# A change to a kernel

A Trainium2 kernel in raw Bass. Each change is traced through the code before it is run; then its result is given, and at the end why.

## The inputs

From the reference program:

~~~python
kernel_name = 'mk_conv_seq_d1_conv_nchw256_r4_8aa79f'
~~~

The reference program's inputs, by name, type and shape:

~~~text
x: float32 [16, 64, 16, 16]
L0_conv_norm1_g: float32 [64]
L0_conv_norm1_b: float32 [64]
L0_conv_in_w: float32 [192, 64]
L0_conv_in_b: float32 [192]
L0_conv_out_w: float32 [64, 64]
L0_conv_out_b: float32 [64]
L0_conv_proj_w: float32 [64, 64]
L0_conv_proj_b: float32 [64]
L0_conv_norm2_g: float32 [64]
L0_conv_norm2_b: float32 [64]
L0_conv_fc1_w: float32 [256, 64]
L0_conv_fc1_b: float32 [256]
L0_conv_fc2_w: float32 [64, 256]
L0_conv_fc2_b: float32 [64]
~~~

## The kernel

This version passes the check below.

~~~python
from contextlib import ExitStack
import numpy as np
import concourse.bass as bass
from concourse import mybir
F32 = mybir.dt.float32
F32R = mybir.dt.float32r
ALU = mybir.AluOpType
ACT = mybir.ActivationFunctionType
AX = mybir.AxisListType
B, C, HH, WW = 16, 64, 16, 16
WIN, SHIFT = 8, 4
HEADS = 8
D = C // HEADS
HIDDEN = 4 * C
EPS = 1e-6
P = 128
TOK = HH * WW
TILES = B // 2
L = WIN * WIN
BLK = TOK // P
GRP = BLK * 2
SLOTS = 4
RG = SLOTS * D
M2 = HIDDEN // P
STEP = 2 * TOK
STEPS = TILES // 2
ALL = TILES * TOK
QB = 4
VB = 5
AHEAD = 3
NV = 10
B1, BQK, QS, BV, OUTB, PROJB, B2, FC2B, FC1B = 0, 1, 2, 3, 4, 5, 6, 7, 8
E_VEC = 0
E_SEL = E_VEC + NV
E_SPREAD = E_SEL + 8
E_ONES = E_SPREAD + 16
E_SLOT = E_ONES + 2
E_ROW = E_SLOT + SLOTS
E_G1 = E_ROW + 2
E_IN = E_G1 + 2
EARLY = E_IN + 3 * C
LATE = HIDDEN + M2 * C + 2 * P + C
def swin_block_kernel(nc, x_tok_d, x_ch_d, early_d, ident_d, late_d, out_d):
    ctx = ExitStack()
    with ctx:
        def sb(name, shape, dtype=F32):
            return ctx.enter_context(nc.sbuf_tensor(name, shape, dtype))
        def bank(name, n=1):
            return ctx.enter_context(nc.psum_tensor(name, [P, n, 512], F32))
        def sem(name):
            return ctx.enter_context(nc.semaphore(name))
        x_tok = sb("x_tok", [P, ALL])
        x_ch = sb("x_ch", [P, ALL])
        early = sb("early", [P, EARLY])
        ident_sb = sb("ident_sb", [P, P])
        ident = ident_sb[:]
        late = sb("late", [P, LATE])
        vec = early[:, E_VEC:E_VEC + NV]
        sel8 = early[:, E_SEL:E_SEL + 8]
        spread16 = early[:, E_SPREAD:E_SPREAD + 16]
        ones2 = early[:, E_ONES:E_ONES + 2]
        slot_mask = early[:, E_SLOT:E_SLOT + SLOTS]
        row_mask = early[:, E_ROW:E_ROW + 2]
        g1 = early[:, E_G1:E_G1 + 1]
        g2 = early[:, E_G1 + 1:E_G1 + 2]
        w_in_t = early[:, E_IN:EARLY]
        w_fc1_t = late[:, 0:HIDDEN]
        w_fc2_t = late[:, HIDDEN:HIDDEN + M2 * C]
        w_v_x = late[0:C, HIDDEN + M2 * C:HIDDEN + M2 * C + P]
        out_w_x = late[0:C, HIDDEN + M2 * C + P:HIDDEN + M2 * C + 2 * P]
        proj_w_t = late[0:C, HIDDEN + M2 * C + 2 * P:LATE]
        mean_w = sb("mean_w", [C, P])
        w_scaled = sb("w_scaled", [P, 3 * C])
        w_qkv = sb("w_qkv", [P, 3 * C])
        b_qk = sb("b_qk", [P, 1])
        b_v = sb("b_v", [P, 1])
        w_out = sb("w_out", [P, 2, C])
        b_out = sb("b_out", [P, 1])
        w_fc1_s = sb("w_fc1_s", [P, HIDDEN])
        w_fc1 = sb("w_fc1", [P, HIDDEN])
        b_fc1 = sb("b_fc1", [P, M2])
        minus_sel = sb("minus_sel", [P, 4, 2, L], F32R)
        zeros = sb("zeros", [P, P])
        stats1 = sb("stats1", [P, 2, GRP, 6])
        mv1 = sb("mv1", [P, 2, GRP, 2])
        var1 = sb("var1", [P, 2, GRP])
        rstd1 = sb("rstd1", [P, 2, GRP])
        minus_half = sb("minus_half", [P, GRP])
        xhat = sb("xhat", [P, 2, TOK])
        xn = sb("xn", [P, 2, TOK])
        qk = sb("qk", [P, QB, 2, TOK])
        masked = sb("masked", [P, QB, SLOTS, 2, TOK])
        vz = sb("vz", [P, VB, 2, BLK, HEADS, 4 * D])
        row_max = sb("row_max", [P, 32])
        max_t = sb("max_t", [P, 32])
        max_x = sb("max_x", [P, 2, 512], F32R)
        probs = sb("probs", [P, 2, 1024])
        sums = sb("sums", [P, 16, 32])
        recip = sb("recip", [P, 16, 2])
        attn_tok = sb("attn_tok", [P, 16, 16])
        attn = sb("attn", [P, TOK])
        y_all = sb("y_all", [P, ALL])
        y_sq = sb("y_sq", [P, TOK])
        y_mean = sb("y_mean", [P, BLK, 2])
        y_msq = sb("y_msq", [P, BLK, 2])
        y_var = sb("y_var", [P, BLK, 2])
        rstd2 = sb("rstd2", [P, 2, BLK, 2])
        z_all = sb("z_all", [P, ALL])
        hidden = sb("hidden", [P, 2, M2, 2, STEP])
        result = sb("result", [P, 2, STEP])
        ps_s = bank("ps_s", 2)
        ps_t = bank("ps_t", 2)
        ps_m = bank("ps_m", 2)
        ps_u = bank("ps_u")
        ps_o = bank("ps_o")
        early_loaded = sem("early_loaded")
        ident_loaded = sem("ident_loaded")
        late_loaded = sem("late_loaded")
        xch_loaded = sem("xch_loaded")
        zeros_set = sem("zeros_set")
        half_set = sem("half_set")
        mean_w_set = sem("mean_w_set")
        masked_zeroed = [sem(f"masked_zeroed{i}") for i in range(QB)]
        vz_zeroed = sem("vz_zeroed")
        vz_zeroed_act = sem("vz_zeroed_act")
        vz_zeroed_dve = sem("vz_zeroed_dve")
        vz_set = sem("vz_set")
        bias_product_done = sem("bias_product_done")
        b_qk_made = sem("b_qk_made")
        w_in_scaled = sem("w_in_scaled")
        w_in_mean_done = sem("w_in_mean_done")
        w_qkv_made = sem("w_qkv_made")
        minus_sel_made = sem("minus_sel_made")
        late_products_done = sem("late_products_done")
        late_weights_made = sem("late_weights_made")
        w_fc1_scaled = sem("w_fc1_scaled")
        w_fc1_mean_done = sem("w_fc1_mean_done")
        w_fc1_made = sem("w_fc1_made")
        x_stats_done = sem("x_stats_done")
        x_moments_done = sem("x_moments_done")
        x_var_done = sem("x_var_done")
        x_rstd_done = sem("x_rstd_done")
        x_scaled = sem("x_scaled")
        x_transposed = sem("x_transposed")
        xn_copied = sem("xn_copied")
        qk_projected = sem("qk_projected")
        v_projected = sem("v_projected")
        qk_first_copied = sem("qk_first_copied")
        qk_copied = sem("qk_copied")
        v_copied = sem("v_copied")
        k_masked_dve = sem("k_masked_dve")
        k_masked_act = sem("k_masked_act")
        k_masked = [sem(f"k_masked{i}") for i in range(QB)]
        q_masked = [sem(f"q_masked{i}") for i in range(QB)]
        scores_done = sem("scores_done")
        max_found = sem("max_found")
        max_transposed = sem("max_transposed")
        max_spread = sem("max_spread")
        scores_shifted = sem("scores_shifted")
        probs_done = sem("probs_done")
        values_weighed = sem("values_weighed")
        sums_transposed = sem("sums_transposed")
        recip_done = sem("recip_done")
        attn_scaled = sem("attn_scaled")
        attn_done = sem("attn_done")
        out_projected = sem("out_projected")
        y_done = sem("y_done")
        y_squared = sem("y_squared")
        y_summed = sem("y_summed")
        y_mean_done = sem("y_mean_done")
        y_msq_done = sem("y_msq_done")
        y_var_done = sem("y_var_done")
        y_rstd_done = sem("y_rstd_done")
        y_rstd_spread = sem("y_rstd_spread")
        z_done = sem("z_done")
        fc1_done = sem("fc1_done")
        gelu_done = sem("gelu_done")
        fc2_done = sem("fc2_done")
        result_done = sem("result_done")
        xtok_loaded = [sem(f"xtok_loaded{i}") for i in range(4)]
        stored = [sem(f"stored{s}") for s in range(STEPS)]
        XTOK = [(0, 1), (1, 2), (2, 4), (4, 8)]
        def xtok_load(k):
            return next(i for i, (a, b) in enumerate(XTOK) if a <= k < b)
        def tile_ok(k):
            return 0 <= k < TILES
        def tokens(k):
            return slice(k * TOK, (k + 1) * TOK)
        def score_bank(k, w):
            return ps_t if k == 0 and w == 1 else ps_s
        def store_parts(s):
            return [(0, STEP // 2), (STEP // 2, STEP)] if s == STEPS - 1 else [(0, STEP)]
        def spread_bank(k):
            if k < TILES - 3:
                return ps_m[:, 1, :]
            return (ps_m, ps_u, ps_o)[k - TILES + 3][:, 0, :]
        def fc1_bank(s, m):
            return (ps_s, ps_t, ps_m)[(2 * s + m) % 3]
        def fc2_bank(s, a=0):
            return ps_o if s == 2 else ps_m if a else ps_u
        block = ctx.enter_context(nc.Block())
        @block.sync
        def _(sp):
            def mask_heads(k, dst, src, done, heads=SLOTS):
                b = k % QB
                sp.wait_ge(qk_copied, k + 1)
                if k < QB:
                    sp.wait_ge(masked_zeroed[k], 1)
                else:
                    sp.wait_ge(scores_shifted, 2 * (k - QB) + 2)
                for h in range(heads):
                    sp.dma_start(masked[dst + h:dst + C:SLOTS, b, h], qk[src + h:src + C:SLOTS, b]).then_inc(done, 16)
            for i, (a, b) in enumerate(XTOK[:2]):
                sp.dma_start(x_tok[:, a * TOK:b * TOK], x_tok_d[:, a * TOK:b * TOK]).then_inc(xtok_loaded[i], 16)
            mask_heads(0, C, 0, q_masked[0])
            for k in range(1, TILES):
                mask_heads(k, 0, C, k_masked[k % QB], 2 if k == 1 else SLOTS)
                mask_heads(k, C, 0, q_masked[k % QB])
            for s in range(STEPS):
                for i, (a, b) in enumerate(store_parts(s)):
                    sp.wait_ge(result_done, s + 1 + i)
                    sp.dma_start(out_d[:, s * STEP + a:s * STEP + b], result[:, s % 2, a:b]).then_inc(stored[s], 16)
            for s in range(STEPS):
                sp.wait_ge(stored[s], 16 * len(store_parts(s)))
        @block.tensor
        def _(pe):
            def warm_up(products, ps=ps_t):
                for _ in range(products):
                    nc.tensor.matmul(ps[:, 0, 0:P], zeros[:], zeros[:], start=True, stop=True)
            def x_transpose(k):
                pe.wait_ge(x_scaled, k + 1)
                if k == 0:
                    pe.wait_ge(ident_loaded, 16)
                if k >= 1:
                    pe.wait_ge(v_copied, 2 * k)
                for n in range(BLK):
                    ins = nc.tensor.transpose(ps_m[:, 0, n * P:(n + 1) * P],
                                              xhat[:, k % 2, n * P:(n + 1) * P], ident)
                ins.then_inc(x_transposed, 1)
            def project_qk(k):
                pe.wait_ge(xn_copied, k + 1)
                if k >= 2 * AHEAD + 1:
                    pe.wait_ge(z_done, k - 2 * AHEAD)
                for w in range(2):
                    r = slice(C * w, C * w + C)
                    for s in range(2):
                        ins = nc.tensor.matmul(ps_m[C * s:C * s + C, w, 0:TOK], w_qkv[r, C * s:C * s + C],
                                               xn[r, k % 2, :], start=True, stop=True, tile_position=(C * w, C * s))
                ins.then_inc(qk_projected, 1)
            def project_v(k):
                if k == 0:
                    pe.wait_ge(qk_copied, 1)
                for n in range(BLK):
                    for w in range(2):
                        r = slice(C * w, C * w + C)
                        for u in range(2):
                            t = slice((2 * n + u) * L, (2 * n + u + 1) * L)
                            ins = nc.tensor.matmul(ps_m[C * u:C * u + C, w, TOK + n * C:TOK + (n + 1) * C],
                                                   xn[r, k % 2, t], w_qkv[r, 2 * C:3 * C],
                                                   start=True, stop=True, tile_position=(C * w, C * u))
                ins.then_inc(v_projected, 1)
            def project_qkv(k):
                project_qk(k)
                project_v(k)
            def score_unit(ps, base, stationary, k, w, n, g, u):
                b = k % QB
                r = base + RG * g
                t = slice((2 * n + u) * L, (2 * n + u + 1) * L)
                return nc.tensor.matmul(ps[L * u:L * u + L, g, n * TOK:(n + 1) * TOK], qk[r:r + RG, b, w, t],
                                        masked[r:r + RG, b, :, w, t], start=(n == 0), stop=True,
                                        skip_group_check=True, tile_position=(r, L * u))
            def scores_ready(k, w):
                if k == 0:
                    pe.wait_ge(k_masked_dve, w + 1)
                    pe.wait_ge(k_masked_act, w + 1)
                elif w == 0:
                    pe.wait_ge(k_masked[k % QB], 64 * (k // QB) + (0, 32, 64, 64)[k % QB])
                if k == 1 and w == 0:
                    pe.wait_ge(k_masked_dve, 3)
                if k >= 1:
                    pe.wait_ge(max_found, 2 * k + w)
            def scores_t_ready(k, w):
                if w == 0:
                    pe.wait_ge(q_masked[k % QB], 64 * (k // QB) + 64)
                if k + w == 0:
                    pe.wait_ge(max_found, 2)
                if k + w >= 1:
                    pe.wait_ge(probs_done, 2 * k + w)
            def scores(k, w):
                scores_ready(k, w)
                for n in range(BLK):
                    for g in range(2):
                        for u in range(2):
                            ins = score_unit(score_bank(k, w), 0, qk, k, w, n, g, u)
                ins.then_inc(scores_done, 1)
            def scores_both(k, w, j, v):
                scores_ready(k, w)
                scores_t_ready(j, v)
                for n in range(BLK):
                    for g in range(2):
                        for u in range(2):
                            ins = score_unit(ps_s, 0, qk, k, w, n, g, u)
                    if n == BLK - 1:
                        ins.then_inc(scores_done, 1)
                    for g in range(2):
                        for u in range(2):
                            score_unit(ps_t, C, qk, j, v, n, g, u)
            def scores_t(j, w):
                scores_t_ready(j, w)
                for n in range(BLK):
                    for g in range(2):
                        for u in range(2):
                            score_unit(ps_t, C, qk, j, w, n, g, u)
            def shift_scores(k, w):
                if w == 0:
                    pe.wait_ge(max_spread, k + 1)
                if k + w == 0:
                    pe.wait_ge(minus_sel_made, 1)
                for g in range(2):
                    ins = nc.tensor.matmul(ps_t[:, g, :], minus_sel[:, 2 * w + g].rearrange("q u j -> q (u j)"),
                                           max_x[:, k % 2, :], start=False, stop=True, skip_group_check=True)
                ins.then_inc(scores_shifted, 1)
            def weigh_values(k, w):
                pe.wait_ge(probs_done, 2 * k + w + 1)
                if w == 0:
                    pe.wait_ge(v_copied, 2 * k + 2)
                    if k >= 1:
                        pe.wait_ge(sums_transposed, k)
                    if k in (0, VB - 1):
                        pe.wait_ge(vz_set, 4 if k else 2)
                u5 = ps_u[:, 0, :].rearrange("q (w n e g i) -> q w n e g i", w=2, n=BLK, e=2, g=2)
                for g in range(2):
                    for n in range(BLK):
                        for h in range(SLOTS):
                            c = ((g * BLK + n) * SLOTS + h) * L
                            ins = nc.tensor.matmul(u5[32 * h:32 * h + 32, w, n, :, g, :],
                                                   vz[:, k % VB, w, n, SLOTS * g + h, :], probs[:, w, c:c + L],
                                                   start=True, stop=True, tile_position=(0, 32 * h))
                ins.then_inc(values_weighed, 1)
            def project_out(k):
                pe.wait_ge(attn_done, k + 1)
                if k == 0:
                    pe.wait_ge(late_weights_made, 6)
                    pe.wait_ge(w_fc1_made, 1)
                if k >= 1:
                    pe.wait_ge(y_var_done, k)
                o4 = ps_o[:, 0, 0:TOK].rearrange("q (n u i) -> q n u i", n=BLK, u=2)
                for u in range(2):
                    for j in range(4):
                        w, c = j // 2, 32 * (j % 2)
                        ins = nc.tensor.matmul(o4[32 * j:32 * j + 32, :, u, :], w_out[:, u, c:c + 32],
                                               attn[:, w * P:(w + 1) * P], start=True, stop=True, tile_position=(0, 32 * j))
                ins.then_inc(out_projected, 1)
            def y_sum(k):
                pe.wait_ge(y_done, k + 1)
                pe.wait_ge(y_squared, k + 1)
                for n in range(BLK):
                    for s in range(2):
                        for j in range(4):
                            c = n * P + 32 * j
                            src = y_sq[:, c:c + 32] if s else y_all[:, k * TOK + c:k * TOK + c + 32]
                            ins = nc.tensor.matmul(ps_o[32 * j:32 * j + 32, 0, 4 * n + 2 * s:4 * n + 2 * s + 2], src, ones2,
                                                   start=True, stop=True, tile_position=(0, 32 * j))
                ins.then_inc(y_summed, 1)
            def y_spread(k):
                pe.wait_ge(y_rstd_done, k + 1)
                if k < TILES - 3:
                    pe.wait_ge(v_copied, 2 * min(k + 2 * AHEAD + 1, TILES))
                elif k == TILES - 2:
                    pe.wait_ge(sums_transposed, TILES)
                elif k == TILES - 1:
                    pe.wait_ge(y_var_done, TILES)
                for n in range(BLK):
                    for j in range(4):
                        ins = nc.tensor.matmul(spread_bank(k)[32 * j:32 * j + 32, n * P:(n + 1) * P],
                                               rstd2[:, k % 2, n, j // 2:j // 2 + 1].to_broadcast([P, 32]), ident,
                                               start=True, stop=True, tile_position=(0, 32 * j))
                ins.then_inc(y_rstd_spread, 1)
            def fc1(s, m):
                i = 2 * s + m
                pe.wait_ge(z_done, max(2 * s + 2, TILES - 2 if i == 2 else 0))
                if i == 0:
                    pe.wait_ge(w_fc1_made, 1)
                if i == 1:
                    pe.wait_ge(probs_done, 2 * TILES)
                if i >= 3:
                    pe.wait_ge(gelu_done, i - 2)
                for w in range(2):
                    r = slice(C * w, C * w + C)
                    ins = nc.tensor.matmul(fc1_bank(s, m)[:, w, :], w_fc1[r, m * P:(m + 1) * P],
                                           z_all[r, s * STEP:(s + 1) * STEP],
                                           start=True, stop=True, tile_position=(C * w, 0))
                ins.then_inc(fc1_done, 1)
            def fc2(s):
                pe.wait_ge(gelu_done, 2 * s + 2)
                if s == 0:
                    pe.wait_ge(z_done, TILES - 1)
                if s == 1:
                    pe.wait_ge(result_done, 1)
                if s == STEPS - 1:
                    pe.wait_ge(result_done, 2)
                for a, b in store_parts(s):
                    for m in range(M2):
                        for w in range(2):
                            ins = nc.tensor.matmul(fc2_bank(s, a)[C * w:C * w + C, 0, a:b], w_fc2_t[:, m * C:(m + 1) * C],
                                                   hidden[:, s % 2, m, w, a:b], start=(m == 0), stop=(m == M2 - 1),
                                                   tile_position=(0, C * w), skip_group_check=True)
                    ins.then_inc(fc2_done, 1)
            def late_products():
                pe.wait_ge(late_loaded, 16)
                pe.wait_ge(b_qk_made, 1)
                nc.tensor.matmul(ps_o[:, 0, 0:C], out_w_x, proj_w_t, start=True, stop=True)
                for w in range(2):
                    nc.tensor.matmul(ps_o[C * w:C * w + C, 0, C:C + 1], proj_w_t, vec[0:C, OUTB:OUTB + 1],
                                     start=True, stop=True)
                for m in range(M2):
                    nc.tensor.matmul(ps_o[:, 0, C + 1 + m:C + 2 + m], w_fc1_t[0:C, m * P:(m + 1) * P],
                                     vec[0:C, B2:B2 + 1], start=True, stop=True)
                nc.tensor.matmul(ps_o[:, 0, C + 3:C + 4], w_v_x, vec[0:C, B1:B1 + 1],
                                 start=True, stop=True).then_inc(late_products_done, 1)
            def fc1_mean():
                pe.wait_ge(w_fc1_scaled, 1)
                nc.tensor.matmul(ps_o[:, 0, TOK:2 * TOK], mean_w[:], w_fc1_s[0:C, :],
                                 start=True, stop=True).then_inc(w_fc1_mean_done, 1)
            def bias_of_v():
                pe.wait_ge(late_weights_made, 5)
                for w in range(2):
                    ins = nc.tensor.matmul(ps_o[C * w:C * w + C, 0, C + 4:C + 5], w_out[:, 0, :], b_v[:],
                                           start=True, stop=True)
                ins.then_inc(late_products_done, 1)
            def first_slot():
                scores_t(0, 0)
                shift_scores(0, 0)
                x_transpose(2)
                warm_up(2, ps_u)
                project_qkv(2)
                late_products()
                warm_up(2, ps_u)
                scores_both(1, 0, 0, 1)
                shift_scores(0, 1)
                x_transpose(3)
                weigh_values(0, 0)
                scores(1, 1)
                project_qkv(3)
                fc1_mean()
                bias_of_v()
            def slot(t):
                more = tile_ok(t + 1)
                if more:
                    scores_both(t + 1, 0, t, 0)
                else:
                    scores_t(t, 0)
                if t == 1:
                    x_transpose(AHEAD + 1)
                shift_scores(t, 0)
                if t == 1:
                    weigh_values(0, 1)
                if tile_ok(t + AHEAD):
                    project_qkv(t + AHEAD)
                if t >= 2:
                    weigh_values(t - 1, 1)
                    y_sum(t - 2)
                if more:
                    scores_both(t + 1, 1, t, 1)
                else:
                    scores_t(t, 1)
                shift_scores(t, 1)
                if tile_ok(t + AHEAD + 1):
                    x_transpose(t + AHEAD + 1)
                weigh_values(t, 0)
                if not more:
                    fc1(0, 0)
                    weigh_values(t, 1)
                project_out(t - 1)
                if t >= AHEAD:
                    y_spread(t - AHEAD)
                if not more:
                    y_spread(TILES - 3)
            pe.wait_ge(zeros_set, 1)
            warm_up(8)
            pe.wait_ge(early_loaded, 16)
            nc.tensor.matmul(ps_o[:, 0, 0:1], w_in_t[0:C, 0:2 * C], vec[0:C, B1:B1 + 1],
                             start=True, stop=True).then_inc(bias_product_done, 1)
            warm_up(3)
            pe.wait_ge(mean_w_set, 1)
            pe.wait_ge(w_in_scaled, 1)
            nc.tensor.matmul(ps_u[:, 0, 0:3 * C], mean_w[:], w_scaled[0:C, :],
                             start=True, stop=True).then_inc(w_in_mean_done, 1)
            warm_up(1)
            x_transpose(0)
            warm_up(2)
            pe.wait_ge(w_qkv_made, 1)
            project_qk(0)
            warm_up(4)
            project_v(0)
            warm_up(2)
            scores(0, 0)
            x_transpose(1)
            scores(0, 1)
            project_qkv(1)
            warm_up(2, ps_u)
            first_slot()
            for t in range(1, TILES):
                slot(t)
            fc1(0, 1)
            y_sum(TILES - 2)
            fc1(1, 0)
            project_out(TILES - 1)
            fc1(1, 1)
            y_spread(TILES - 2)
            y_sum(TILES - 1)
            fc2(0)
            y_spread(TILES - 1)
            fc1(2, 0)
            fc1(2, 1)
            fc2(1)
            fc1(3, 0)
            fc1(3, 1)
            fc2(2)
            fc2(3)
        @block.vector
        def _(dve):
            def groups(ap):
                return ap.rearrange("q (n c) -> q n c", n=GRP)
            def ln1_stats(k):
                b = k % 2
                dve.wait_ge(xtok_loaded[xtok_load(k)], 16)
                if k >= 2:
                    dve.wait_ge(x_var_done, k - 1)
                for n in range(GRP):
                    c = k * TOK + n * C
                    nc.vector.bn_stats(stats1[:, b, n, :], x_tok[:, c:c + C]).then_inc(x_stats_done, 1)
                dve.wait_ge(x_stats_done, GRP * k + GRP)
                for n in range(GRP):
                    ins = nc.vector.bn_aggr(mv1[:, b, n, :], stats1[:, b, n, :])
                ins.then_inc(x_moments_done, 1)
            def find_max(k, w):
                dve.wait_ge(scores_done, 2 * k + w + 1)
                if k >= 1:
                    dve.wait_ge(max_transposed, k)
                nc.vector.tensor_reduce(row_max[:, 16 * w:16 * w + 16],
                                        score_bank(k, w)[:].rearrange("q g (h j) -> q (g h) j", j=L),
                                        axis=AX.X, op=ALU.max).then_inc(max_found, 1)
            def transpose_max(k):
                dve.wait_ge(max_found, 2 * k + 2)
                if k >= 1:
                    dve.wait_ge(max_spread, k)
                nc.vector.transpose(max_t[:], row_max[:]).then_inc(max_transposed, 1)
            def normalise(k):
                dve.wait_ge(values_weighed, 2 * k + 2)
                if k >= 1:
                    dve.wait_ge(attn_scaled, k)
                nc.vector.transpose(sums[:].rearrange("q n r -> q (n r)"), ps_u[:, 0, :]).then_inc(sums_transposed, 1)
                dve.wait_ge(sums_transposed, k + 1)
                nc.vector.reciprocal(recip[:], sums[:, :, 2 * D:2 * D + 2]).then_inc(recip_done, 1)
                dve.wait_ge(recip_done, k + 1)
                if k >= 1:
                    dve.wait_ge(attn_done, k)
                nc.vector.tensor_tensor(attn_tok[:].rearrange("q n (u d) -> q n u d", u=2),
                                        sums[:, :, 0:2 * D].rearrange("q n (u d) -> q n u d", u=2),
                                        recip[:].unsqueeze(3).to_broadcast([P, 16, 2, D]),
                                        op=ALU.mult).then_inc(attn_scaled, 1)
                dve.wait_ge(attn_scaled, k + 1)
                if k >= 1:
                    dve.wait_ge(out_projected, k)
                nc.vector.transpose(attn[:], attn_tok[:].rearrange("q n e -> q (n e)")).then_inc(attn_done, 1)
            def residual(k):
                dve.wait_ge(out_projected, k + 1)
                if k == 0:
                    dve.wait_ge(xch_loaded, 16)
                    dve.wait_ge(late_weights_made, 6)
                nc.vector.scalar_tensor_tensor(y_all[:, tokens(k)], ps_o[:, 0, 0:TOK], b_out[:, 0:1], x_ch[:, tokens(k)],
                                               op0=ALU.add, op1=ALU.add).then_inc(y_done, 1)
            def ln2_var(k):
                o = ps_o[:, 0, 0:8].rearrange("q (n s w) -> q n s w", n=BLK, s=2)
                dve.wait_ge(y_summed, k + 1)
                if k >= TILES - 2:
                    dve.wait_ge(y_var_done, k)
                    nc.vector.tensor_copy(y_mean[:], o[:, :, 0, :]).then_inc(y_mean_done, 1)
                    dve.wait_ge(y_mean_done, k - TILES + 3)
                    nc.vector.tensor_tensor(y_msq[:], y_mean[:], y_mean[:], op=ALU.mult).then_inc(y_msq_done, 1)
                dve.wait_ge(y_msq_done, k + 1)
                if k >= 1:
                    dve.wait_ge(y_rstd_done, k)
                nc.vector.scalar_tensor_tensor(y_var[:], o[:, :, 1, :], EPS, y_msq[:],
                                               op0=ALU.add, op1=ALU.subtract).then_inc(y_var_done, 1)
            def ln2_scale(k):
                dve.wait_ge(y_rstd_spread, k + 1)
                nc.vector.tensor_tensor(z_all[:, tokens(k)], y_all[:, tokens(k)], spread_bank(k)[:, 0:TOK],
                                        op=ALU.mult).then_inc(z_done, 1)
            def mask_k_first(w):
                if w == 0:
                    dve.wait_ge(qk_first_copied, 1)
                else:
                    dve.wait_ge(qk_copied, 1)
                for h in range(3):
                    ins = nc.vector.tensor_scalar(masked[0:C, 0, h, w], qk[C:P, 0, w], slot_mask[C:P, h:h + 1], None,
                                                  op0=ALU.mult)
                ins.then_inc(k_masked_dve, 1)
            def late_weights():
                dve.wait_ge(late_products_done, 1)
                for u in range(2):
                    nc.vector.tensor_scalar(w_out[:, u, :], ps_o[:, 0, 0:C], row_mask[:, u:u + 1], None,
                                            op0=ALU.mult).then_inc(late_weights_made, 1)
                nc.vector.tensor_tensor(b_fc1[:], ps_o[:, 0, C + 1:C + 1 + M2], vec[:, FC1B:FC1B + M2],
                                        op=ALU.add).then_inc(late_weights_made, 1)
                nc.vector.tensor_tensor(b_out[:], ps_o[:, 0, C:C + 1], vec[:, PROJB:PROJB + 1],
                                        op=ALU.add).then_inc(late_weights_made, 1)
                nc.vector.tensor_tensor(b_v[:], ps_o[:, 0, C + 3:C + 4], vec[:, BV:BV + 1],
                                        op=ALU.add).then_inc(late_weights_made, 1)
                nc.vector.tensor_scalar(w_fc1_s[:], w_fc1_t, g2, None, op0=ALU.mult).then_inc(w_fc1_scaled, 1)
            def late_bias():
                dve.wait_ge(late_weights_made, 5)
                dve.wait_ge(late_products_done, 2)
                nc.vector.tensor_tensor(b_out[:], b_out[:], ps_o[:, 0, C + 4:C + 5], op=ALU.add).then_inc(late_weights_made, 1)
                dve.wait_ge(w_fc1_mean_done, 1)
                dve.wait_ge(w_fc1_scaled, 1)
                nc.vector.tensor_tensor(w_fc1[:], w_fc1_s[:], ps_o[:, 0, TOK:2 * TOK],
                                        op=ALU.subtract).then_inc(w_fc1_made, 1)
            def set_ones(first, last):
                v = vz[:, first:last].rearrange("q b w n h e -> q (b w n h) e")
                for u in range(2):
                    nc.vector.memset(v[L * u:L * u + L, :, 2 * D + u:2 * D + u + 1], 1.0).then_inc(vz_set, 1)
            def spread_max_dve(k):
                dve.wait_ge(max_transposed, k + 1)
                nc.vector.tensor_tensor(max_x[:, k, :].rearrange("q (n i) -> q n i", n=16),
                                        max_t[:].unsqueeze(1).to_broadcast([P, 16, 32]),
                                        spread16.unsqueeze(2).to_broadcast([P, 16, 32]),
                                        op=ALU.mult).then_inc(max_spread, 1)
            def mask_k_second():
                dve.wait_ge(qk_copied, 2)
                dve.wait_ge(masked_zeroed[1], 1)
                for h in (2, 3):
                    ins = nc.vector.tensor_scalar(masked[0:C, 1, h], qk[C:P, 1], slot_mask[C:P, h:h + 1], None,
                                                  op0=ALU.mult)
                ins.then_inc(k_masked_dve, 1)
            def finish(s):
                dve.wait_ge(y_done, 2 * s + 2)
                if s >= 2:
                    dve.wait_ge(stored[s - 2], 16)
                for i, (a, b) in enumerate(store_parts(s)):
                    dve.wait_ge(fc2_done, s + 1 + i)
                    nc.vector.scalar_tensor_tensor(result[:, s % 2, a:b], fc2_bank(s, a)[:, 0, a:b], vec[:, FC2B:FC2B + 1],
                                                   y_all[:, s * STEP + a:s * STEP + b],
                                                   op0=ALU.add, op1=ALU.add).then_inc(result_done, 1)
            def slot(t):
                if tile_ok(t + 1):
                    find_max(t + 1, 0)
                if t == 0:
                    late_weights()
                elif tile_ok(t + AHEAD + 2):
                    ln1_stats(t + AHEAD + 2)
                if tile_ok(t - 1):
                    normalise(t - 1)
                if tile_ok(t - 2):
                    ln2_var(t - 2)
                if tile_ok(t + 1):
                    find_max(t + 1, 1)
                    transpose_max(t + 1)
                if t == 0:
                    spread_max_dve(1)
                    ln1_stats(AHEAD + 2)
                    late_bias()
                    dve.wait_ge(vz_zeroed, 2)
                    set_ones(VB - 1, VB)
                if tile_ok(t - 1):
                    residual(t - 1)
                if tile_ok(t - AHEAD):
                    ln2_scale(t - AHEAD)
            nc.vector.memset(zeros[:], 0.0).then_inc(zeros_set, 1)
            nc.vector.memset(mean_w[:], 1.0 / C).then_inc(mean_w_set, 1)
            nc.vector.memset(masked[:, 0].rearrange("q h w t -> q (h w t)"), 0.0).then_inc(masked_zeroed[0], 1)
            nc.vector.memset(vz[:, 1].rearrange("q w n h e -> q (w n h e)"), 0.0).then_inc(vz_zeroed_dve, 1)
            ln1_stats(0)
            dve.wait_ge(early_loaded, 16)
            nc.vector.tensor_scalar(w_scaled[:, 0:C], w_in_t[:, 0:C], g1, float(D) ** -0.5,
                                    op0=ALU.mult, op1=ALU.mult)
            nc.vector.tensor_scalar(w_scaled[:, C:3 * C], w_in_t[:, C:3 * C], g1, None,
                                    op0=ALU.mult).then_inc(w_in_scaled, 1)
            ln1_stats(1)
            dve.wait_ge(w_in_mean_done, 1)
            dve.wait_ge(w_in_scaled, 1)
            nc.vector.tensor_tensor(w_qkv[:], w_scaled[:], ps_u[:, 0, 0:3 * C], op=ALU.subtract).then_inc(w_qkv_made, 1)
            dve.wait_ge(bias_product_done, 1)
            nc.vector.tensor_scalar(b_qk[:], ps_o[:, 0, 0:1], vec[:, BQK:BQK + 1], vec[:, QS:QS + 1],
                                    op0=ALU.add, op1=ALU.mult).then_inc(b_qk_made, 1)
            ln1_stats(2)
            mask_k_first(0)
            mask_k_first(1)
            find_max(0, 0)
            find_max(0, 1)
            transpose_max(0)
            spread_max_dve(0)
            mask_k_second()
            ln1_stats(3)
            dve.wait_ge(vz_zeroed, 1)
            dve.wait_ge(vz_zeroed_dve, 1)
            dve.wait_ge(vz_zeroed_act, 2)
            set_ones(0, VB - 1)
            ln1_stats(4)
            for t in range(TILES):
                slot(t)
            ln2_scale(TILES - 3)
            normalise(TILES - 1)
            ln2_var(TILES - 2)
            residual(TILES - 1)
            ln2_scale(TILES - 2)
            ln2_var(TILES - 1)
            finish(0)
            ln2_scale(TILES - 1)
            finish(1)
            finish(2)
            finish(3)
        @block.scalar
        def _(act):
            def copy_xn(k):
                act.wait_ge(x_transposed, k + 1)
                if k >= 2:
                    act.wait_ge(v_projected, k - 1)
                nc.scalar.activation(xn[:, k % 2, :], ps_m[:, 0, 0:TOK], ACT.Copy).then_inc(xn_copied, 1)
            def copy_qk(k):
                act.wait_ge(v_projected, k + 1)
                if k >= QB:
                    act.wait_ge(scores_shifted, 2 * (k - QB) + 2)
                nc.scalar.activation(qk[:, k % QB], ps_m[:, :, 0:TOK], ACT.Identity,
                                     bias=b_qk[:, 0:1]).then_inc(qk_copied, 1)
            def copy_qk_first():
                act.wait_ge(qk_projected, 1)
                act.wait_ge(b_qk_made, 1)
                for w in range(2):
                    nc.scalar.activation(qk[:, 0, w], ps_m[:, w, 0:TOK], ACT.Identity,
                                         bias=b_qk[:, 0:1]).then_inc(qk_copied if w else qk_first_copied, 1)
            def copy_v(k):
                act.wait_ge(v_projected, k + 1)
                if k in (0, VB - 1):
                    act.wait_ge(vz_zeroed, 2 if k else 1)
                elif k == 1:
                    act.wait_ge(vz_zeroed_dve, 1)
                elif k < VB:
                    act.wait_ge(vz_zeroed_act, k - 1)
                if k >= VB:
                    act.wait_ge(values_weighed, 2 * (k - VB) + 2)
                for u in range(2):
                    r = slice(L * u, L * u + L)
                    nc.scalar.activation(
                        vz[r, k % VB, :, :, :, D * u:D * u + D].rearrange("q w n h d -> q w (n h) d"),
                        ps_m[r, :, TOK:TOK + P].rearrange("q w (m d) -> q w m d", d=D),
                        ACT.Copy).then_inc(v_copied, 1)
            def exponentiate(k, w):
                act.wait_ge(scores_shifted, 2 * k + w + 1)
                if k >= 1:
                    act.wait_ge(values_weighed, 2 * (k - 1) + w + 1)
                nc.scalar.activation(probs[:, w, :], ps_t[:].rearrange("q g c -> q (g c)"), ACT.Exp).then_inc(probs_done, 1)
            def square_y(k):
                act.wait_ge(y_done, k + 1)
                if k >= 1:
                    act.wait_ge(y_summed, k)
                nc.scalar.activation(y_sq[:], y_all[:, tokens(k)], ACT.Square).then_inc(y_squared, 1)
            def mask_k_first():
                act.wait_ge(qk_copied, 1)
                act.wait_ge(masked_zeroed[0], 1)
                for w in range(2):
                    nc.scalar.activation(masked[0:C, 0, 3, w], qk[C:P, 0, w], ACT.Copy,
                                         scale=slot_mask[C:P, 3:4]).then_inc(k_masked_act, 1)
            def square_mean(k):
                act.wait_ge(y_summed, k + 1)
                if k >= 1:
                    act.wait_ge(y_var_done, k)
                nc.scalar.activation(y_msq[:], ps_o[:, 0, 0:8].rearrange("q (n s w) -> q n s w", n=BLK, s=2)[:, :, 0, :],
                                     ACT.Square).then_inc(y_msq_done, 1)
            def gelu(s, m):
                act.wait_ge(fc1_done, 2 * s + m + 1)
                if s == 0 and m == 0:
                    act.wait_ge(late_weights_made, 3)
                if s >= 2:
                    act.wait_ge(fc2_done, s - 1)
                nc.scalar.activation(hidden[:, s % 2, m], fc1_bank(s, m)[:], ACT.Gelu,
                                     bias=b_fc1[:, m:m + 1]).then_inc(gelu_done, 1)
            def slot(t):
                exponentiate(t, 0)
                if tile_ok(t + AHEAD):
                    copy_qk(t + AHEAD)
                    copy_v(t + AHEAD)
                if tile_ok(t - 2):
                    square_mean(t - 2)
                exponentiate(t, 1)
                if tile_ok(t + AHEAD + 1):
                    copy_xn(t + AHEAD + 1)
                if tile_ok(t - 1) and tile_ok(t + 1):
                    square_y(t - 1)
            act.dma_start(early[:], early_d).then_inc(early_loaded, 16)
            act.dma_start(ident_sb[:], ident_d).then_inc(ident_loaded, 16)
            for i, (a, b) in enumerate(XTOK[2:], 2):
                act.dma_start(x_tok[:, a * TOK:b * TOK], x_tok_d[:, a * TOK:b * TOK]).then_inc(xtok_loaded[i], 16)
                if i == 2:
                    act.dma_start(late[:], late_d).then_inc(late_loaded, 16)
            act.dma_start(x_ch[:], x_ch_d).then_inc(xch_loaded, 16)
            act.wait_ge(early_loaded, 16)
            nc.scalar.activation(minus_sel[:].rearrange("q a u j -> q (a u) j"), sel8.unsqueeze(2).to_broadcast([P, 8, L]),
                                 ACT.Copy).then_inc(minus_sel_made, 1)
            act.wait_ge(zeros_set, 1)
            for b in (2, 3):
                nc.scalar.activation(vz[:, b].rearrange("q w n h e -> q (w n h e)"), zeros[:, 0:1].to_broadcast([P, 1024]),
                                     ACT.Copy).then_inc(vz_zeroed_act, 1)
            copy_xn(0)
            copy_qk_first()
            mask_k_first()
            copy_v(0)
            copy_xn(1)
            copy_qk(1)
            copy_v(1)
            copy_xn(2)
            exponentiate(0, 0)
            copy_qk(2)
            copy_v(2)
            exponentiate(0, 1)
            copy_xn(3)
            copy_qk(3)
            copy_v(3)
            copy_xn(4)
            for t in range(1, TILES):
                slot(t)
            gelu(0, 0)
            square_y(TILES - 2)
            gelu(0, 1)
            gelu(1, 0)
            square_y(TILES - 1)
            gelu(1, 1)
            for s in range(2, STEPS):
                for m in range(M2):
                    gelu(s, m)
        @block.gpsimd
        def _(pool):
            def groups(ap):
                return ap.rearrange("q (n c) -> q n c", n=GRP)
            def ln1_rstd(k):
                b = k % 2
                pool.wait_ge(x_moments_done, k + 1)
                nc.gpsimd.tensor_scalar(var1[:, b, :], mv1[:, b, :, 1], 1.0, EPS,
                                        op0=ALU.mult, op1=ALU.add).then_inc(x_var_done, 1)
                pool.wait_ge(x_var_done, k + 1)
                nc.gpsimd.tensor_tensor(rstd1[:, b, :], var1[:, b, :], minus_half[:], op=ALU.pow).then_inc(x_rstd_done, 1)
            def ln1_scale(k):
                b = k % 2
                pool.wait_ge(x_rstd_done, k + 1)
                if k >= 2:
                    pool.wait_ge(x_transposed, k - 1)
                nc.gpsimd.tensor_tensor(groups(xhat[:, b, :]), groups(x_tok[:, tokens(k)]),
                                        rstd1[:, b, :].unsqueeze(2).to_broadcast([P, GRP, C]),
                                        op=ALU.mult).then_inc(x_scaled, 1)
            def spread_max(k):
                pool.wait_ge(max_transposed, k + 1)
                if k >= 2:
                    pool.wait_ge(scores_shifted, 2 * (k - 2) + 2)
                nc.gpsimd.tensor_tensor(max_x[:, k % 2, :].rearrange("q (n i) -> q n i", n=16),
                                        max_t[:].unsqueeze(1).to_broadcast([P, 16, 32]),
                                        spread16.unsqueeze(2).to_broadcast([P, 16, 32]),
                                        op=ALU.mult).then_inc(max_spread, 1)
            def ln2_rstd(k):
                pool.wait_ge(y_var_done, k + 1)
                if k >= 2:
                    pool.wait_ge(y_rstd_spread, k - 1)
                nc.gpsimd.tensor_tensor(rstd2[:, k % 2].rearrange("q n w -> q (n w)"), y_var[:].rearrange("q n w -> q (n w)"),
                                        minus_half[:], op=ALU.pow).then_inc(y_rstd_done, 1)
            def zero_values(b):
                nc.gpsimd.memset(vz[:, b].rearrange("q w n h e -> q (w n h e)"), 0.0).then_inc(vz_zeroed, 1)
            def slot(t):
                if tile_ok(t + AHEAD + 2):
                    ln1_rstd(t + AHEAD + 2)
                    ln1_scale(t + AHEAD + 2)
                if tile_ok(t - 2):
                    ln2_rstd(t - 2)
                if t >= 1 and tile_ok(t + 1):
                    spread_max(t + 1)
            def zero_masked(b):
                nc.gpsimd.memset(masked[:, b].rearrange("q h w t -> q (h w t)"), 0.0).then_inc(masked_zeroed[b], 1)
            nc.gpsimd.memset(minus_half[:], -0.5).then_inc(half_set, 1)
            zero_masked(1)
            zero_masked(2)
            zero_values(0)
            pool.wait_ge(half_set, 1)
            for k in range(2):
                ln1_rstd(k)
                ln1_scale(k)
            pool.wait_ge(early_loaded, 16)
            ln1_rstd(2)
            ln1_scale(2)
            pool.wait_ge(max_found, 1)
            zero_masked(3)
            ln1_rstd(3)
            ln1_scale(3)
            zero_values(VB - 1)
            ln1_rstd(4)
            ln1_scale(4)
            for t in range(TILES):
                slot(t)
            ln2_rstd(TILES - 2)
            ln2_rstd(TILES - 1)
def kernel(**inputs):
    import concourse.bacc as bacc
    from concourse.bass_utils import run_bass_kernel_spmd
    a = {k.replace("L0_conv_", ""): np.asarray(v) for k, v in inputs.items()}
    f = a["x"].dtype
    xr = np.roll(a["x"], (-SHIFT, -SHIFT), (2, 3)).reshape(2, TILES, C, HH // WIN, WIN, WW // WIN, WIN)
    x_ch = xr.transpose(0, 2, 1, 3, 5, 4, 6).reshape(P, ALL)
    x_tok = xr.transpose(5, 4, 6, 1, 3, 0, 2).reshape(P, ALL)
    q = np.arange(P)
    ident = np.eye(P, dtype=f)
    row_ch = (q // D // 2 % 2 * SLOTS + q // 32) * D + q % D
    qk_ch = (q % C // 32 * SLOTS + q % SLOTS) * D + q % 32 // SLOTS
    slot_mask = np.zeros((P, SLOTS), f)
    slot_mask[q, q % SLOTS] = 1
    in_w = np.concatenate([a["in_w"][qk_ch[:C]], a["in_w"][C + qk_ch[:C]], a["in_w"][2 * C:]], 0)
    sel8 = np.zeros((P, 4, 2), f)
    sel8[q, q % 32 // 8, q // L] = -1
    spread16 = np.zeros((P, 8, 2), f)
    spread16[q, q % 8, q // 32 % 2] = 1
    ones2 = np.zeros((P, 2), f)
    ones2[q, q // C] = 1.0 / C
    row_mask = np.zeros((P, 2), f)
    row_mask[q, q // D % 2] = 1
    def twice(v):
        return np.concatenate([v, v], 0)
    in_b = a["in_b"]
    q_scale = np.where(q < C, float(D) ** -0.5, 1.0).astype(f)
    vecs = np.stack([twice(a["norm1_b"]), np.concatenate([in_b[:C][qk_ch[:C]], in_b[C:2 * C][qk_ch[:C]]]), q_scale, in_b[2 * C:][row_ch],
                     twice(a["out_b"]), twice(a["proj_b"]), twice(a["norm2_b"]),
                     twice(a["fc2_b"]), a["fc1_b"][:P], a["fc1_b"][P:]], 1)
    early = np.concatenate([vecs, sel8.reshape(P, 8), spread16.reshape(P, 16), ones2, slot_mask, row_mask,
                            twice(a["norm1_g"])[:, None], twice(a["norm2_g"])[:, None], twice(in_w.T)], 1)
    late = np.concatenate([twice(a["fc1_w"].T),
                           a["fc2_w"].T.reshape(M2, P, C).transpose(1, 0, 2).reshape(P, M2 * C),
                           twice(a["in_w"][2 * C:].T[:, row_ch]), twice(a["out_w"][:, row_ch]),
                           twice(a["proj_w"].T)], 1)
    nc = bacc.Bacc("TRN2", target_bir_lowering=False, num_devices=1)
    arrays, args = {}, []
    for name, v in (("x_tok_d", x_tok), ("x_ch_d", x_ch), ("early_d", early), ("ident_d", ident), ("late_d", late)):
        arrays[name] = np.ascontiguousarray(v)
        args.append(nc.dram_tensor(name, v.shape, mybir.dt.from_np(v.dtype), kind="ExternalInput").ap())
    args.append(nc.dram_tensor("out_d", (P, ALL), F32, kind="ExternalOutput").ap())
    swin_block_kernel(nc, *args)
    r = run_bass_kernel_spmd(nc, [arrays], core_ids=[0])
    out = np.asarray(r.results[0]["out_d"]).reshape(2, C, TILES, HH // WIN, WW // WIN, WIN, WIN)
    out = out.transpose(0, 2, 1, 3, 5, 4, 6).reshape(B, C, HH, WW)
    return np.roll(out, (SHIFT, SHIFT), (2, 3))
~~~

## The check

Each version is built for the chip and then run in the instruction-level simulator with its race detector on. The run must end, and the outputs must be finite and agree with the reference within bounds. A version can fail by a data race, a semaphore race, a deadlock, NaN or inf, wrong values, a read of memory that it has not written, or a refusal by the build. The simulator fills memory that was never written with NaN and refuses most reads of bytes that still belong to an earlier tile. The race detector takes semaphore waits and drains, with what follows from them, as order. Queue order serves between TensorE's matmuls and transposes, except in the row-tile case below; on another engine it does not order a compute instruction's write after an earlier compute instruction's read, whatever the distance. It also counts as data races, when nothing orders them, two engines on one PSUM bank and 32-partition quadrant, reads included; two matmuls from different row tiles of one tiling mode into one bank and quadrant; and two Pool instructions in which different Q7 cores both read or both write the same 16 partitions, the cores being counted from each operand's start partition. A wait on an engine's compute instruction covers its earlier compute instructions. Most reads of SBUF or PSUM bytes last written under another tensor's name are refused, padding included.

## Change 1, to the kernel above

~~~diff
--- before.py
+++ after.py
@@ -104,7 +104,8 @@
         y_mean = sb("y_mean", [P, BLK, 2])
         y_msq = sb("y_msq", [P, BLK, 2])
         y_var = sb("y_var", [P, BLK, 2])
-        rstd2 = sb("rstd2", [P, 2, BLK, 2])
+        rstd2 = sb("rstd2", [P, BLK, 2])
+        rstd2_x = sb("rstd2_x", [P, 2, BLK, P])
         z_all = sb("z_all", [P, ALL])
         hidden = sb("hidden", [P, 2, M2, 2, STEP])
         result = sb("result", [P, 2, STEP])
@@ -171,6 +172,7 @@
         y_msq_done = sem("y_msq_done")
         y_var_done = sem("y_var_done")
         y_rstd_done = sem("y_rstd_done")
+        y_rstd_wide = sem("y_rstd_wide")
         y_rstd_spread = sem("y_rstd_spread")
         z_done = sem("z_done")
         fc1_done = sem("fc1_done")
@@ -363,7 +365,7 @@
                                                    start=True, stop=True, tile_position=(0, 32 * j))
                 ins.then_inc(y_summed, 1)
             def y_spread(k):
-                pe.wait_ge(y_rstd_done, k + 1)
+                pe.wait_ge(y_rstd_wide, k + 1)
                 if k < TILES - 3:
                     pe.wait_ge(v_copied, 2 * min(k + 2 * AHEAD + 1, TILES))
                 elif k == TILES - 2:
@@ -371,10 +373,7 @@
                 elif k == TILES - 1:
                     pe.wait_ge(y_var_done, TILES)
                 for n in range(BLK):
-                    for j in range(4):
-                        ins = nc.tensor.matmul(spread_bank(k)[32 * j:32 * j + 32, n * P:(n + 1) * P],
-                                               rstd2[:, k % 2, n, j // 2:j // 2 + 1].to_broadcast([P, 32]), ident,
-                                               start=True, stop=True, tile_position=(0, 32 * j))
+                    ins = nc.tensor.transpose(spread_bank(k)[:, n * P:(n + 1) * P], rstd2_x[:, k % 2, n, :], ident)
                 ins.then_inc(y_rstd_spread, 1)
             def fc1(s, m):
                 i = 2 * s + m
@@ -467,13 +466,13 @@
                 shift_scores(t, 1)
                 if tile_ok(t + AHEAD + 1):
                     x_transpose(t + AHEAD + 1)
+                if t >= AHEAD:
+                    y_spread(t - AHEAD)
                 weigh_values(t, 0)
                 if not more:
                     fc1(0, 0)
                     weigh_values(t, 1)
                 project_out(t - 1)
-                if t >= AHEAD:
-                    y_spread(t - AHEAD)
                 if not more:
                     y_spread(TILES - 3)
             pe.wait_ge(zeros_set, 1)
@@ -858,10 +857,17 @@
                                         op=ALU.mult).then_inc(max_spread, 1)
             def ln2_rstd(k):
                 pool.wait_ge(y_var_done, k + 1)
+                if k >= 1:
+                    pool.wait_ge(y_rstd_wide, k)
+                nc.gpsimd.tensor_tensor(rstd2[:].rearrange("q n w -> q (n w)"), y_var[:].rearrange("q n w -> q (n w)"),
+                                        minus_half[:], op=ALU.pow).then_inc(y_rstd_done, 1)
+            def ln2_widen(k):
+                pool.wait_ge(y_rstd_done, k + 1)
                 if k >= 2:
                     pool.wait_ge(y_rstd_spread, k - 1)
-                nc.gpsimd.tensor_tensor(rstd2[:, k % 2].rearrange("q n w -> q (n w)"), y_var[:].rearrange("q n w -> q (n w)"),
-                                        minus_half[:], op=ALU.pow).then_inc(y_rstd_done, 1)
+                nc.gpsimd.tensor_scalar(rstd2_x[:, k % 2].rearrange("q n (w c) -> q n w c", w=2),
+                                        rstd2[:].unsqueeze(3).to_broadcast([P, BLK, 2, C]), 1.0, None,
+                                        op0=ALU.mult).then_inc(y_rstd_wide, 1)
             def zero_values(b):
                 nc.gpsimd.memset(vz[:, b].rearrange("q w n h e -> q (w n h e)"), 0.0).then_inc(vz_zeroed, 1)
             def slot(t):
@@ -872,6 +878,8 @@
                     ln2_rstd(t - 2)
                 if t >= 1 and tile_ok(t + 1):
                     spread_max(t + 1)
+                if tile_ok(t - 2):
+                    ln2_widen(t - 2)
             def zero_masked(b):
                 nc.gpsimd.memset(masked[:, b].rearrange("q h w t -> q (h w t)"), 0.0).then_inc(masked_zeroed[b], 1)
             nc.gpsimd.memset(minus_half[:], -0.5).then_inc(half_set, 1)
@@ -894,8 +902,9 @@
             ln1_scale(4)
             for t in range(TILES):
                 slot(t)
-            ln2_rstd(TILES - 2)
-            ln2_rstd(TILES - 1)
+            for k in (TILES - 2, TILES - 1):
+                ln2_rstd(k)
+                ln2_widen(k)
 def kernel(**inputs):
     import concourse.bacc as bacc
     from concourse.bass_utils import run_bass_kernel_spmd
~~~

### Trace

1. The hunks, in order.
- `rstd2` shrinks from `[P, 2, BLK, 2]` to `[P, BLK, 2]`, and `rstd2_x` `[P, 2, BLK, P]` is added (2 KiB per partition).
- A semaphore `y_rstd_wide` is added.
- `y_spread` waits on `y_rstd_wide` instead of `y_rstd_done`.
- Its eight matmuls become two transposes of `rstd2_x[:, k % 2, n, :]` into `spread_bank(k)`.
- In the PE `slot`, `y_spread(t - AHEAD)` moves from after `project_out(t - 1)` to before `weigh_values(t, 0)`.
- Pool: `ln2_rstd` writes the single `rstd2`, and the new `ln2_widen` fills `rstd2_x`. In `slot` the widening follows `spread_max`; the tail becomes a loop over tiles 6 and 7.

2. Shapes and values. `rstd2[:].unsqueeze(3).to_broadcast([P, BLK, 2, C])` is [128, 2, 2, 64], and the output view of `rstd2_x[:, k % 2]` is the same. Column c of block n holds the value of image c // 64. Transposed, row c holds each token's rstd for image c // 64. The removed matmuls used `j // 2` for rows 32j to 32j+31, which is the same mapping. Both Pool operands are fp32 in SBUF; the Pool engine touches no PSUM here. The transpose takes fp32 in and out with `ident`, and 256 fp32 columns fit one 2 KiB bank. `ident_loaded` was waited on in `x_transpose(0)`, earlier on the PE queue.

3. Is every byte of `rstd2_x` written before it is read? `ln2_widen(k)` writes all of slot k % 2 and increments `y_rstd_wide`; `y_spread(k)` waits for k + 1. `ln2_widen(k)` waits `y_rstd_done` k + 1, so `rstd2` is complete despite the Q7 cores running apart. Overwriting `rstd2` in `ln2_rstd(k)` waits `y_rstd_wide` k, and overwriting the `rstd2_x` slot waits `y_rstd_spread` k - 1, which is tile k - 2. These buffers are ordered.

4. Can the move deadlock? At t = 3 `y_spread(0)` needs `y_rstd_wide` 1, from Pool slot 2. That comes after `ln2_rstd(0)` (needs `ln2_var(0)` in DVE slot 2, hence `y_sum(0)` in PE slot 2) and `spread_max(3)` (needs `transpose_max(3)`, hence `scores_both(3, 1, ...)` in PE slot 2). All lie in the previous slot. `v_copied` 14 needs `project_qkv(6)`, issued earlier in PE slot 3, and `copy_v(6)`, whose `values_weighed` 4 was met in slot 2. At t = 7 `y_rstd_wide` 5 needs Pool slot 6; `ln2_widen(4)` there waits `y_rstd_spread` 3, from PE slot 5. No cycle appears.

5. Now the bank. For k < 5, `spread_bank(k)` is `ps_m[:, 1, :]`, read by DVE in `ln2_scale(k)`. What keeps `y_spread(k)` from writing it while `ln2_scale(k - 1)` is still reading? No wait inside `y_spread` names `z_done`. `ln2_scale(t - 4)` is the last instruction of DVE slot t - 1. `y_rstd_wide` for tile t - 3 goes back to `ln2_var(t - 3)`, earlier in that same DVE slot, so it gives no order. In the old place `weigh_values(t, 0)` (`sums_transposed` t) and `project_out(t - 1)` (`attn_done` t) came first. Both are satisfied by `normalise(t - 1)` in DVE slot t, after that read. The move puts `y_spread` ahead of both.

6. Other covers, trip by trip.
- t = 3: k = 0, with no earlier `ln2_scale`.
- t = 4: `project_qk(7)` waits `z_done` 1, so `ln2_scale(0)` is over.
- t = 5: there is no projection, since tile 8 does not exist. `scores_both(6, 1, 5, 1)` waits `max_found` 13. Tiles 0 to 5 give 12; the 13th is `find_max(6, 0)` in DVE slot 5, later than `ln2_scale(1)` in slot 4. Covered.
- t = 6: `max_found` 15 is `find_max(7, 0)` in DVE slot 6, later than `ln2_scale(2)`. Covered.

7. t = 7: `more` is false, so `scores_t` replaces `scores_both`, and no `scores_ready` runs. The waits on PE before `y_spread(4)` are these.
- `scores_t(7, 0)`: `q_masked[3]` and `probs_done` 14.
- `shift_scores(7, 0)`: `max_spread` 8, from `spread_max(7)` after `transpose_max(7)` in DVE slot 6, before `residual(5)` and `ln2_scale(3)`.
- `weigh_values(6, 1)`: `probs_done` 14.
- `y_sum(5)`: `y_done` 6, which is `residual(5)`, the DVE instruction just before `ln2_scale(3)`; and `y_squared` 6, which depends on the same one.
- `scores_t(7, 1)`: `probs_done` 15, from `exponentiate(7, 0)`, whose waits are `scores_shifted` 15 and `values_weighed` 13, both PE.
- `y_spread(4)`: `y_rstd_wide` 5, from `ln2_var(4)` in DVE slot 6, before the read; and `v_copied` 16, from ACT.

8. Does any of these pass through DVE slot 7 or `z_done` 4 indirectly? The SP queue's masking waits on `qk_copied` and `scores_shifted` only. ACT's slot 6 ends with `square_y(5)`, needing `y_done` 6. `project_qk(7)` supplied only `z_done` 1. `find_max(7, 0)` and `(7, 1)` belong to DVE slot 6 and precede the read. `y_rstd_spread` 4 starts `ln2_scale(3)`; it does not end it. So nothing orders the DVE read of `ps_m[:, 1, 0:256]` in `ln2_scale(3)` before the PE transposes of `y_spread(4)` into the same columns. The Trainium skill's PSUM page says the chip does not arbitrate a TensorE write against a VectorE read on one bank and quadrant; software must guard it with semaphores.

9. Remaining places. `y_spread(5)` at the end of slot 7 uses `ps_m` bank 0, whose readers finished by `v_copied` 16. Tiles 6 and 7 keep their waits `sums_transposed` 8 and `y_var_done` 8 for `ps_u` and `ps_o`. The Pool tail's order, rstd then widen per tile, needs `y_rstd_spread` 5 and 6 for tiles 6 and 7, issued on PE after their own widenings permit; no cycle.

10. Weighing. Values, shapes and the new buffers hold up, and no hang was found. The one fault is the missing order in slot 7 between `ln2_scale(3)` and `y_spread(4)` on `ps_m` bank 1, absent on every schedule because no wait chain exists. The detector, which goes by waits, is expected to report a data race.

Verdict before the run: it fails with a data race (chance of passing: 5 in 100).

### Result

The version failed with a data race.

~~~text
PsumBankConflict: PSUM bank conflict (core 0): PE WRITE(ps_m) and the earlier DVE READ(ps_m) both use PSUM bank 5, partitions 0-31, and nothing orders them: the earlier instruction is DVE instruction #157 and engine PE is only synchronized with DVE instructions through #156.
Prior Instruction I-1601 : DVE TensorTensor wait:S[y_rstd_spread]>=4 out=[dt.float32@z_all_set+768:[[2048, 128], [1, 256]]] in=[dt.float32@y_all_set+768:[[2048, 128], [1, 256]], dt.float32@ps_m_set+512:[[1024, 128], [1, 256]]] op=AluOpType.mult  update:S[z_done]++1
Current Instruction I-1129 :  PE Matmult wait:S[v_copied]>=16 out=[dt.float32@ps_m_set+512:[[1024, 128], [1, 128]]] in=[dt.float32@ident_sb_set:[[128, 128], [1, 128]], dt.float32@rstd2_x_set:[[512, 128], [1, 128]]] start_tensor_calc=True stop_tensor_calc=True is_transpose=True tile_size=(128, 128) tile_position=(0, 0) 
~~~

## Trying a fix

Steps 5 to 8 found this fault: PE `I-1129` is the first transpose of `y_spread(4)`, DVE `I-1601` is `ln2_scale(3)`, and bank 5 is `ps_m[:, 1, :]`. The repair must supply `z_done` k before `y_spread(k)` reuses that bank, keeping the new place.

~~~diff
--- before.py
+++ after.py
@@ -369,4 +369,6 @@
                 if k < TILES - 3:
                     pe.wait_ge(v_copied, 2 * min(k + 2 * AHEAD + 1, TILES))
+                    if k >= 1:
+                        pe.wait_ge(z_done, k)
                 elif k == TILES - 2:
                     pe.wait_ge(sums_transposed, TILES)
~~~

For tiles 1 to 4 the wait for `z_done` k covers `ln2_scale(k - 1)`, the last reader of the shared bank. That read sits at the end of DVE slot t - 1 and needs only PE work up to slot t - 1, so no cycle arises. Tiles 5 to 7 use other banks with their own waits. The remaining risk is a later conflict that the first message hid; the tail's waits were recounted and none was found. Chance of passing: 93 in 100.

The patched version passed the check.

The pass confirms that the patched version keeps order; it was not run on a chip. The patch cures the fault and keeps the change. Only tile 4's overlap with `ln2_scale(3)` is given up, since other waits cover tiles 1 to 3. "the last reader" is false for tile 1: that is `copy_v(7)`, covered by `v_copied` 16. "with their own waits" is false for tile 5, which relies on that earlier wait.

## Why change 1 failed

The deciding rule is the one that the Trainium skill's PSUM page gives: hardware does not arbitrate a TensorE write and a VectorE read on one bank and quadrant, so a semaphore has to order them. Before the change, `sums_transposed` 7 and `attn_done` 7, passed by PE before `y_spread(4)`, protected the read. A chip can therefore be harmed, by a collision or by overwritten rstd values; how often was not measured.

The trace in hindsight. Steps 5 to 8 decided it: step 5 named two passed-over waits, step 6 cleared t = 4, 5 and 6, and steps 7 and 8 left `y_done` 6 as the last order before `y_spread(4)`. Recounting gives the same numbers. Step 8's "only" is too strong: the SP masking of tiles 0 to 3 also waits on `masked_zeroed`, but early memsets increment it, so it gives no order here. No step rested on left-out lines.

The result confirms the pair and that this is the first failure. The pass of the patched version settles, for the simulator, the open doubts of steps 2, 3, 4 and 9: the transpose's values, the `rstd2_x` slots, the Pool order and the last tiles' banks. The trace named no second fault, and none showed.

To carry over. When a PSUM write is moved earlier on its queue, list the waits of the instructions it passes and check, in every trip including the last where branches drop instructions, that another wait still covers every other engine's earlier access to that bank and quadrant.
